# A change to a kernel

A Trainium2 kernel in raw Bass. Each change is traced through the code before it is run; then its result is given, and at the end why.

## The inputs

From the reference program:

~~~python
kernel_name = 'mk_decoder_preln_d2_seqx_r8_f08f6e'
~~~

The reference program's inputs, by name, type and shape:

~~~text
x: float32 [8, 128, 128]
ctx_768: float32 [8, 77, 96]
L0_attn_Wq: float32 [128, 1024]
L0_attn_Wkv: float32 [128, 2048]
L0_attn_Wo: float32 [1024, 128]
L0_attn_bo: float32 [128]
L0_attn_rel_emb: float32 [32, 16]
L0_xattn_Wq: float32 [128, 128]
L0_xattn_bq: float32 [128]
L0_xattn_Wk: float32 [96, 128]
L0_xattn_bk: float32 [128]
L0_xattn_Wv: float32 [96, 128]
L0_xattn_bv: float32 [128]
L0_xattn_Wo: float32 [128, 128]
L0_xattn_bo: float32 [128]
L0_ffn_gate_w: float32 [16, 128]
L0_ffn_expert_bias: float32 [16]
L0_ffn_w_gate: float32 [16, 128, 128]
L0_ffn_w_up: float32 [16, 128, 128]
L0_ffn_w_down: float32 [16, 128, 128]
L0_ffn_shared_gate_w: float32 [128, 128]
L0_ffn_shared_up_w: float32 [128, 128]
L0_ffn_shared_down_w: float32 [128, 128]
L1_attn_Wqkv: float32 [128, 384]
L1_attn_bqkv: float32 [384]
L1_attn_Wout: float32 [128, 128]
L1_attn_bout: float32 [128]
L1_attn_gamma: float32 [128]
L1_attn_beta: float32 [128]
L1_attn_W1: float32 [128, 512]
L1_attn_b1: float32 [512]
L1_attn_W2: float32 [512, 128]
L1_attn_b2: float32 [128]
L1_xattn_Wq: float32 [128, 128]
L1_xattn_bq: float32 [128]
L1_xattn_Wk: float32 [96, 128]
L1_xattn_bk: float32 [128]
L1_xattn_Wv: float32 [96, 128]
L1_xattn_bv: float32 [128]
L1_xattn_Wo: float32 [128, 128]
L1_xattn_bo: float32 [128]
L1_ffn_Wg: float32 [128, 8]
L1_ffn_W1: float32 [8, 128, 512]
L1_ffn_b1: float32 [8, 512]
L1_ffn_W2: float32 [8, 512, 128]
L1_ffn_b2: float32 [8, 128]
~~~

## The kernel

This version passes the check below. Parts that the changes do not touch are left out, as marked.

~~~python
from contextlib import ExitStack
import numpy as np
import concourse.bass as bass
from concourse import mybir
F32 = mybir.dt.float32
BF16 = mybir.dt.bfloat16
F32R = mybir.dt.float32r
ALU = mybir.AluOpType
ACT = mybir.ActivationFunctionType
AX = mybir.AxisListType.X
P = 128
B = 8
T = B * P
PAIRS = B // 2
PT2 = 2 * P
H = 16
DH0 = 64
DH = P // H
NKV = 77
CKV = 96
# ... lines 21 to 30 left out
NG = 4
HG = 4
VW = DH + 1
CLASSES = [(0, 2, 1, 0), (2, 4, 2, 256), (6, 4, 4, 512), (10, 4, 8, 640), (14, 2, 16, 704)]
KEYCOLS = sum(P // s for s in STRIDES)
BLOCKS = [(0, 128, 0, 1), (128, 128, 1, 1), (256, 128, 2, 2), (384, 128, 4, 2), (512, 128, 6, 4), (640, 80, 10, 6)]
def free(ap, dims):
    return bass.AP(tensor=ap.tensor, offset=ap.offset, ap=[list(ap.ap[0])] + [list(d) for d in dims])
def shape_constants():
    head = np.arange(P) // DH
    head_of = (head[:, None] == np.arange(H)[None, :]).astype(np.float32)
    own = np.zeros((P, H), np.float32)
    for _, rows, h0, nh in BLOCKS:
        at = 0
# ... lines 45 to 61 left out
    earlier = (np.arange(P)[:, None] < np.arange(P)[None, :]).astype(np.float32)
# ... lines 63 to 66 left out
def keep_busy(pe, bank, tables, count):
    pick, ident_bf = tables[:2]
    for _ in range(count):
        pe.matmul(bank[:, 0:4 * P], ident_bf[0:CKV, :], pick[:, 0:4, :], start=True, stop=True)
def program(nc, a, out, scratch, spread0):
    ctx = ExitStack()
    def tools(stack, tag):
        def sb(name, shape, dt=F32):
            return stack.enter_context(nc.sbuf_tensor(f"{tag}{name}", shape, dt))
# ... lines 76 to 80 left out
    sb, _, gsem = tools(ctx, "")
    x_all = sb("x_all", [P, B, P])
    xn_all = sb("xn_all", [P, B, P])
    xnT_all = sb("xnT_all", [P, T])
    consts = sb("consts", [P, 2 * P + 2 * H + E1 + HG])
    ident = consts[:, 0:P]
    earlier_f = consts[:, P:2 * P]
    head_of = consts[:, 2 * P:2 * P + H]
    own = consts[:, 2 * P + H:2 * P + 2 * H]
# ... lines 90 to 101 left out
    earlier = sb("earlier", [P, P], BF16)
# ... lines 103 to 111 left out
    tables = (pick, ident_bf, earlier, ones, gate_w, ebias, wg, b2, x_done, routing)
# ... lines 113 to 117 left out
    stats_done, mv_done, rstd_done, normed, turn_done, copied = (
# ... lines 119 to 122 left out
    HB = B // 2
# ... lines 124 to 175 left out
    def attention0():
        SC = float(DH0) ** -0.5
        GROUPS = 4 * B
        BLOCK = 4
        TURN, PV, DOWN, ADD, NORM = 2, 3, 4, 5, 6
# ... lines 181 to 205 left out
        def v_unit(g):
            return next(out_of(k)[1] for k, (what, j, of) in enumerate(fills)
                        if what == "v" and of == g // BLOCK and j == (g % BLOCK) // 2)
        def place(g):
            block, bb = divmod(g, BLOCK)
            half, hg = divmod(block, NG)
            return block, half, hg, bb
        with ExitStack() as st:
# ... lines 214 to 229 left out
            pT = [sb(f"pT{j}", [P, HG, P]) for j in range(2)]
# ... lines 231 to 238 left out
            sbk = ps("score", (P, 2, 512))
            tb = [ps(f"turn{j}", (P, HG, P)) for j in range(2)]
            pvf = ps("pv")
            pvb = pvf[:, 0:2 * P].rearrange("p (c q) -> p c q", c=2)
# ... lines 243 to 259 left out
            def scores():
                return sbk[:, :, 0:2 * P]
            def pairs(t):
                return t[:, :, :].rearrange("p (r c) k -> p r (c k)", r=2)
            @block.sync
            def _(sp):
# ... lines 266 to 271 left out
                sp.dma_start(wkv[:, 0:H * DH0], a["L0_attn_Wkv"][:, 0:H * DH0]).then_inc(S["ld_qk"], 16)
# ... lines 273 to 275 left out
                for hg in range(NG):
                    table = bass.AP(tensor=scratch.tensor, offset=2 * P * HG * hg, ap=[[1, P], [2 * P, HG], [1, P]])
                    sp.dma_start(reversed0[:, HG * hg:HG * hg + HG, :], table).then_inc(S["ld_bias0" if hg == 0 else "ld_bias1"], 16)
                    if hg == 0:
                        sp.dma_start(wkv[:, H * DH0:2 * H * DH0], a["L0_attn_Wkv"][:, H * DH0:2 * H * DH0]).then_inc(
# ... lines 281 to 301 left out
            def _(pe):
# ... lines 303 to 321 left out
                def fill(k_):
                    what, j, of = fills[k_]
                    bank = fb[k_ % 2]
# ... lines 325 to 333 left out
                    elif what == "v":
                        half, hg = divmod(of, NG)
                        if of == 0 and j == 0:
                            pe.wait_ge(S["ld_v"], 16)
                        for i in range(2):
                            b = HB * half + 2 * j + i
                            mm = pe.matmul(bank[:, 2 * P * i:2 * P * i + 2 * P], xnT_all[:, P * b:P * b + P],
                                           wkv[:, H * DH0 + 2 * P * hg:H * DH0 + 2 * P * hg + 2 * P], start=True, stop=True)
                    else:
                        half, hg = divmod(of, NG)
                        pe.wait_ge(copied, half + 1)
                        w = wq if what == "q" else wkv
                        c = 2 * hg + j
                        mm = pe.matmul(bank[:, :], w[:, P * c:P * c + P], xnT_all[:, HT * half:HT * half + HT],
# ... lines 348 to 356 left out
                for n in range(len(fills_at)):
                    if n < GROUPS:
                        of, half, hg, bb = place(n)
                        if bb == 0:
                            pe.wait_ge(S["qk_out"], needed("qk", of))
                        if n >= 1:
                            pe.wait_ge(S["biased"], n)
                        for pr in range(2):
                            for par in range(2):
                                at = slice(DH0 * par, DH0 * par + DH0)
# ... lines 367 to 372 stand in the diff
                        if g >= 2:
                            pe.wait_ge(S["turned_out"], g - 1)
                        else:
                            pe.wait_ge(S["vx_out"], 8)
                        for h in range(HG):
                            mm = pe.transpose(tb[g % 2][:, h, :], p[g % 3][:, h, :], ident)
                        mm.then_inc(S["turn_done"], 1)
                    for k_ in fills_at[n]:
                        fill(k_)
# ... lines 382 to 400 stand in the diff
                        pe.wait_ge(S["oT_out"], g + 1)
                        if half == 1 and hg == 0 and bb == 0:
                            pe.wait_ge(S["x_out"], HB)
                        if hg == NG - 1 and bb >= 1:
                            pe.wait_ge(S["x_out"], HB * half + bb)
                        for c in range(2):
                            mm = pe.matmul(yb[:, bb, :], oT[g % 2][:, c, :], wo[:, 2 * hg + c, :],
                                           start=(hg == 0 and bb == 0 and c == 0), stop=(hg == NG - 1 and c == 1),
# ... lines 409 to 411 left out
            def _(act):
# ... lines 413 to 420 left out
                act.preload_act_table(ACT.Exp)
                act.wait_ge(S["k_mm"], 1)
                act.activation(relT[:, :], p_rel, ACT.Copy).then_inc(S["rel_out"], 1)
# ... lines 424 to 431 left out
                def bias_out(hg):
                    act.wait_ge(S["ld_bias0" if hg == 0 else "ld_bias1"], 16 if hg == 0 else 16 * (NG - 1))
                    act.activation(free(bias0[:, HG * hg, :], [[P, 2], [2 * P, 2], [1, P]]),
                                   free(reversed0[:, HG * hg, P - 1:P], [[2 * P, 2], [P, 2], [-1, P]]),
                                   ACT.Copy).then_inc(S["bias_out"], 1)
                def fill_out(k_):
                    what, j, of = fills[k_]
                    bank = fb[k_ % 2]
# ... lines 440 to 442 left out
                    if what == "x":
                        width = P * len(j)
                        act.activation(xnT_all[:, P * j[0]:P * j[0] + width], bank[:, 0:width], ACT.Copy).then_inc(S["xT_out"], 1)
                    else:
                        if of >= 2:
                            act.wait_ge(S["scores_done"], BLOCK * (of - 1))
                        act.activation((q if what == "q" else k)[of % 2][:, j, :], bank[:, :], ACT.Copy).then_inc(S["qk_out"], 1)
# ... lines 450 to 454 left out
                for n in range(len(fills_at)):
                    g = n - 1
                    if 0 <= g < GROUPS:
                        act.wait_ge(S["max_done"], g + 1)
                        if g >= 3:
                            act.wait_ge(S["turn_done"], g - 2)
# ... lines 461 to 463 left out
                        done.then_inc(S["exp_done"], 1)
# ... lines 465 to 467 left out
                    if 0 <= g < GROUPS:
                        act.wait_ge(S["turn_done"], g + 1)
                        if g >= 2:
                            act.wait_ge(S["pv_done"], g - 1)
                        act.activation(pT[g % 2][:, :, :], tb[g % 2][:, :, :], ACT.Copy).then_inc(S["turned_out"], 1)
# ... lines 473 to 475 left out
            def _(dve):
                dve.memset(ctxT[CKV:CKV + 1, :], 1.0).then_inc(S["ones_set"], 1)
                for l in range(2):
                    dve.memset(vx[l][:, :, :, DH], 1.0).then_inc(S["ones_set"], 1)
# ... lines 480 to 489 left out
                for b in range(B):
                    dve.wait_ge(rstd_done, b // HB + 1)
                    dve.tensor_scalar(xn_all[:, b, :], x_all[:, b, :], mv[:, b, 0:1], rstd[:, b:b + 1],
                                      ALU.subtract, ALU.mult).then_inc(normed, 1)
                def context_values_out(c):
                    dve.wait_ge(S["vx_mm"], c + 1)
                    for l in range(2):
                        src = p_v[c].rearrange("p (b l h d) -> p b l h d", b=2, l=2, d=DH)[:, :, l, :, :]
                        dve.tensor_copy(vx[l][:, 2 * c:2 * c + 2, :, 0:DH], src).then_inc(S["vx_out"], 1)
                def fill_out(k_):
                    what, j, of = fills[k_]
# ... lines 501 to 503 left out
                    if of >= 2:
                        dve.wait_ge(S["pv_done"], BLOCK * (of - 2) + 2 * j + 2)
                    dve.tensor_copy(v[of % 2][:, 2 * j:2 * j + 2, :].rearrange("p b d -> p (b d)"),
                                    fb[k_ % 2][:, :]).then_inc(S["v_out"], 1)
                for k_ in range(len(FIRST)):
                    fill_out(k_)
                for n in range(len(fills_at)):
                    if n < GROUPS:
                        of, half, hg, bb = place(n)
                        dve.wait_ge(S["scores_done"], n + 1)
                        if n < HG:
                            dve.wait_ge(S["bias_out"], 1)
                        elif n < HG * NG:
                            dve.wait_ge(S["bias_out"], hg + 1)
                        if n >= 3:
                            dve.wait_ge(S["exp_done"], n - 2)
                        dve.scalar_tensor_tensor(out=pairs(s[n % 3]), in0=scores(), scalar=SC,
                                                 in1=bias0[:, HG * hg:HG * hg + HG, :].rearrange("p (r c) k -> p r (c k)", r=2),
                                                 op0=ALU.mult, op1=ALU.add).then_inc(S["biased"], 1)
# ... lines 523 to 542 left out
                        dve.tensor_copy(oT[g % 2][:, :, :], pvb).then_inc(S["oT_out"], 1)
                    g = n - ADD
                    if 0 <= g < GROUPS and place(g)[2] == NG - 1:
                        _, half, _, bb = place(g)
# ... lines 547 to 557 left out
                    if 0 <= g < GROUPS and place(g)[2] == NG - 1:
                        _, half, _, bb = place(g)
# ... lines 560 to 597 left out
    def cross_attention(l, loads=None):
        SC = float(DH) ** -0.5
        STEPS = 2 * B
        SLOTS = B + 2
        EXP, TURN, PV = 1, 2, 3
        OUT, BACK, NORM, SLOT, ADD, STATS = PV + 1, PV + 2, PV + 3, PV + 4, PV + 5, PV + 6
        WEIGHTS = TURN - EXP + 1
        KEEP = PV - TURN + 1
        END = 2 * SLOTS + SLOT
        bo = (bo_x0, bo_x1)[l]
        with ExitStack() as st:
# ... lines 609 to 612 left out
            pT = [sb(f"pT{j}", [NKV, 2, HG * P]) for j in range(KEEP)]
# ... lines 614 to 618 left out
            sbk = [ps(f"score{j}", (P, 2, 512)) for j in range(2)]
            tb = ps("turn", (P, 2, 512))
            ob = ps("pv", (P, 4 * P))
# ... lines 622 to 640 left out
            def scores(n):
                return sbk[n % 2][:, :, 0:HG * NKV].rearrange("p u (h k) -> p u h k", h=HG)
# ... lines 643 to 647 left out
            def _(pe):
# ... lines 649 to 654 left out
                for n in range(END):
# ... lines 656 to 666 left out
                    if n < STEPS:
# ... lines 668 to 670 left out
                        for u in range(2):
                            at = 32 * (2 * (n % 2) + u)
# ... lines 673 to 699 left out
                    if 0 <= k < STEPS:
# ... lines 701 to 704 left out
                        for u in range(2):
                            hg = 2 * (k % 2) + u
# ... lines 707 to 723 left out
            def _(act):
# ... lines 725 to 729 left out
                for n in range(END):
# ... lines 731 to 741 left out
                    if 0 <= k < STEPS:
# ... lines 743 to 745 left out
                        act.activation(p[k % WEIGHTS][:, :, :, :], s[k % 3][:, :, :, :], ACT.Exp,
                                       scale=SC).then_inc(S["exp_done"], 1)
# ... lines 748 to 772 left out
                            dve.tensor_reduce(m[n % 3][:, :, :], scores(n), AX, ALU.max).then_inc(S["max_done"], 1)
# ... lines 774 to 842 left out
def split_weights(dve, comb, experts, parts, rest, split, before=0):
# ... lines 844 to 854 left out
def mixture0(nc, tools, spread, x_all, xnT_all, consts, tables, w_hi, w_lo, w_split):
    ident = consts[:, 0:P]
    _, _, _, _, gate_w, ebias, _, _, _, routing = tables
    HALF = T // 2
    HB = B // 2
    SHARED = E0
    UNITS = [(SHARED, 0), (SHARED, 1)] + [(e, half) for half in range(2) for e in range(E0)]
# ... lines 862 to 866 left out
    with ExitStack() as st:
        sb, ps, sem = tools(st, "e0_")
        x_hi, x_lo = (sb(n, [P, T], F32R) for n in ("x_hi", "x_lo"))
        scores, sel, left, mask, comb = (sb(n, [P, B, E0]) for n in ("scores", "sel", "left", "mask", "comb"))
# ... lines 871 to 885 left out
        S = {n: sem(n) for n in names} | routing
# ... lines 887 to 890 left out
        def _(sp):
            for half in range(2):
# ... lines 893 to 896 left out
                for u in range(N):
                    e, of = UNITS[u]
# ... lines 899 to 906 left out
        def _(pe):
# ... lines 908 to 934 left out
            def y_turned(half):
# ... lines 936 to 941 left out
                mm.then_inc(S["turn_done"], 1)
# ... lines 943 to 960 left out
        def _(act):
            def high_part(u):
# ... lines 963 to 965 left out
                act.activation(h_hi[u % 2][:, :], h[u % 2][:, :], ACT.Copy).then_inc(S["hi_done"], 1)
            def combine_out(half):
                part = slice(HALF * half, HALF * half + HALF)
                act.wait_ge(S["wT_turned"], half + 1)
                act.activation(wT[:, part], rb[0:E0, :], ACT.Copy).then_inc(S["wT_ready"], 1)
            def y_out(half):
                act.wait_ge(S["y_done"], LAST_OF[half] + 1)
                act.activation(yT[half][:, :], yb[half][:, :], ACT.Copy).then_inc(S["yT_out"], 1)
            act.wait_ge(S["logits_done"], 1)
            act.activation(scores[:, :, :], logits, ACT.Sigmoid).then_inc(S["scored"], 1)
            for half in range(2):
                part = slice(HALF * half, HALF * half + HALF)
                act.activation(x_hi[:, part], xnT_all[:, part], ACT.Copy).then_inc(S["x_hi_done"], 1)
# ... lines 979 to 995 left out
        def _(pool):
            for u in range(ROUTED, N):
# ... lines 998 to 1002 left out
                pool.tensor_tensor(gc[k % 2][:, :], g[u % 2][:, :], c[k % NC][:, :], ALU.mult).then_inc(S["weighted"], 1)
        @block.vector
        def _(dve):
            for half in range(2):
                part = slice(HALF * half, HALF * half + HALF)
                dve.wait_ge(S["x_hi_done"], half + 1)
                dve.tensor_tensor(x_lo[:, part], xnT_all[:, part], x_hi[:, part].bitcast(F32),
                                  ALU.subtract).then_inc(S["x_lo_done"], 1)
            steps = [0]
            def own_values(*made):
                for ins in made:
                    ins.then_inc(S["step"], 1)
                steps[0] += len(made)
                dve.wait_ge(S["step"], steps[0])
            def route(half):
                mine = range(HB * half, HB * half + HB)
                at = slice(HB * half, HB * half + HB)
# ... lines 1020 to 1026 left out
                dve.scalar_tensor_tensor(out=comb[:, at, :], in0=mask[:, at, :], scalar=ROUTE_SCALE,
                                         in1=free(inv[:, HB * half:HB * half + 1], [[1, HB], [0, E0]]), op0=ALU.mult,
                                         op1=ALU.mult).then_inc(S["combined"], 1)
            def values(u):
                dve.wait_ge(S["up_done"], u + 1)
                if u >= 2:
                    dve.wait_ge(S["lo_done"], u - 1)
                if u < ROUTED:
                    dve.wait_ge(S["gated"], u + 1)
                    by = g[u % 2]
                else:
                    dve.wait_ge(S["weighted"], routed(u) + 1)
                    by = gc[routed(u) % 2]
                dve.tensor_tensor(h[u % 2][:, :], ub[u % 3][:, :], by[:, :], ALU.mult).then_inc(S["made"], 1)
            def low_part(u):
# ... lines 1042 to 1044 left out
                dve.tensor_tensor(h_lo[u % 2][:, :], h[u % 2][:, :], h_hi[u % 2][:, :].bitcast(F32),
                                  ALU.subtract).then_inc(S["lo_done"], 1)
            def add_out(half):
                dve.wait_ge(S["turn_done"], half + 1)
# ... lines 1049 to 1052 left out
            for u in range(N):
                values(u)
                low_part(u)
                if u == 1:
                    route(1)
                if u == LAST_OF[0] + LAG + 2:
                    add_out(0)
            add_out(1)
def attention1(nc, a, tools, layer_norm, x_all, xn_all, xnT_all, consts, rows, cols, eps_pow, tables):
    bout, b2, gamma, beta = (rows[:, k, :] for k in (2, 3, 4, 5))
    ident = consts[:, 0:P]
    head_of = consts[:, 2 * P:2 * P + H]
# ... lines 1065 to 1087 stand in the diff
        wout = sb("wout", [P, P])
# ... lines 1089 to 1096 stand in the diff
        vm = sb("vm", [P, B, H, DH + 1])
        s = [sb(f"s{j}", [P, SPLIT]) for j in range(4)]
        p = [sb(f"p{j}", [P, SPLIT]) for j in range(4)]
        pT = [sb(f"pT{j}", [P, 4, P]) for j in range(2)]
        m = sb("m", [P, 2, H])
        r = sb("r", [P, 2, H])
        o = sb("o", [P, B, P])
        oT = sb("oT", [P, T])
        y = sb("y", [P, B, P])
        hh = sb("hh", [P, B, P])
        hT = oT
        rl = keys_or_relu[:, 0:NF * T].rearrange("p (f t) -> p f t", f=NF)
# ... lines 1109 to 1113 left out
        def loads(sp):
            sp.dma_start(wqkv[:, :], a["L1_attn_Wqkv"]).then_inc(ld, 16)
            sp.dma_start(wout[:, :], a["L1_attn_Wout"]).then_inc(ld, 16)
            sp.dma_start(w1[:, :], a["L1_attn_W1"]).then_inc(ld, 16)
            sp.dma_start(w2[:, :, :], a["L1_attn_W2"].rearrange("(f p) d -> p f d", p=P)).then_inc(ld, 16)
        layer_norm("n3_", loads)
        with ExitStack() as st:
            _, ps, sem = tools(st, "b1_")
            sbk = [ps(f"score{j}") for j in range(4)]
# ... lines 1123 to 1141 stand in the diff
                for h in range(2):
                    for j in (1, 0):
# ... lines 1144 to 1196 stand in the diff
                for b in range(B):
                    pe.wait_ge(S["oT_out"], b // HB + 1)
                    pe.matmul(sbk[2 + b // HB][:, P * (b % HB):P * (b % HB) + P], oT[:, P * b:P * b + P],
                              wout[:, :], start=True, stop=True).then_inc(S["y_done"], 1)
                keep_busy(pe, tb[0].rearrange("p j t -> p (j t)"), tables, 16)
                for h in range(2):
                    pe.wait_ge(S["h_ready"], h + 1)
                    for b in range(HB * h, HB * h + HB):
                        mm = pe.transpose(tb[h][:, b % HB, :], hh[:, b, :], ident)
                    mm.then_inc(S["hT_done"], 1)
                    pe.wait_ge(S["hT_out"], h + 1)
                    for f in range(NF):
                        if h == 1:
                            pe.wait_ge(S["relu_done"], f + 1)
                        pe.matmul(sbk[f][:, :], w1[:, P * f:P * f + P], hT[:, HT * h:HT * h + HT],
                                  start=True, stop=True).then_inc(S["up_done"], 1)
                for h in range(2):
                    for b in range(HB * h, HB * h + HB):
                        for f in range(NF):
                            pe.wait_ge(S["relu_done"], NF * h + f + 1)
                            mm = pe.matmul(pv[h][:, P * (b % HB):P * (b % HB) + P], rl[:, f, P * b:P * b + P], w2[:, f, :],
                                           start=(f == 0), stop=(f == NF - 1))
                    mm.then_inc(S["down_done"], 1)
                keep_busy(pe, tb[0].rearrange("p j t -> p (j t)"), tables, 24)
# ... lines 1221 to 1265 stand in the diff
                                   bias=cols[:, 8:9]).then_inc(S["oT_out"], 1)
                for h in range(2):
                    act.wait_ge(S["hT_done"], h + 1)
                    act.wait_ge(S["y_done"], B)
                    act.activation(hT[:, HT * h:HT * h + HT], tb[h][:, :, :], ACT.Copy).then_inc(S["hT_out"], 1)
                    for f in range(NF):
                        act.wait_ge(S["up_done"], NF * h + f + 1)
                        act.activation(rl[:, f, HT * h:HT * h + HT], sbk[f][:, :], ACT.Relu,
# ... lines 1274 to 1285 stand in the diff
                    h = slice(HB * (k % 2), HB * (k % 2) + HB)
                    pool.wait_ge(S["var_ready"], k + 1)
# ... lines 1288 to 1334 stand in the diff
                        ins.then_inc(S["step"], 1)
                    steps[0] += len(made)
                    dve.wait_ge(S["step"], steps[0])
                def halves(ap):
                    return [ap[:, HB * h:HB * h + HB, :] for h in range(2)]
                def norm(k, h):
                    of_half = range(HB * h, HB * h + HB)
                    own_values(*[dve.bn_stats(st6[:, b, :], y[:, b, :]) for b in of_half])
# ... lines 1343 to 1346 left out
                    own_values(*[dve.tensor_scalar(y[:, b, :], y[:, b, :], mv[:, b, 0:1], rstd[:, b:b + 1],
                                                   ALU.subtract, ALU.mult) for b in of_half])
                    own_values(dve.tensor_tensor(ys[h], ys[h], free(gamma, [[0, HB], [1, P]]), ALU.mult))
                ys, hs, xs, ns = halves(y), halves(hh), halves(x_all), halves(xn_all)
                own_values(*[dve.tensor_tensor(ns[h], ns[h], free(bout, [[0, HB], [1, P]]), ALU.add) for h in range(2)])
                for h in range(2):
                    dve.wait_ge(S["y_done"], HB * (h + 1))
                    own_values(dve.tensor_tensor(ys[h], sbk[2 + h][:, :].rearrange("p (b d) -> p b d", d=P),
                                                 ns[h], ALU.add))
                for h in range(2):
                    norm(h, h)
                    dve.tensor_tensor(hs[h], ys[h], free(beta, [[0, HB], [1, P]]), ALU.add).then_inc(S["h_ready"], 1)
                dve.wait_ge(S["h_ready"], 2)
                own_values(*[dve.tensor_tensor(ns[h], hs[h], free(b2, [[0, HB], [1, P]]), ALU.add) for h in range(2)],
# ... lines 1361 to 1366 left out
def mixture1(nc, a, tools, cross_attention, x_all, xn_all, xnT_all, consts, tables):
    ident = consts[:, 0:P]
    rank = consts[:, 2 * P + 2 * H:2 * P + 2 * H + E1]
    pick, ident_bf, earlier, ones, _, _, wg, b2, x_done, routing = tables
    NF = FF // P
    with ExitStack() as top:
        sb, _, top_sem = tools(top, "m1_")
# ... lines 1374 to 1383 left out
        parts = sb("parts", [P, B, CKV], BF16)
# ... lines 1385 to 1402 left out
        with ExitStack() as st:
# ... lines 1404 to 1421 left out
            UNITS = 2 * E1
# ... lines 1423 to 1690 left out
~~~

## The check

Each version is built for the chip and then run in the instruction-level simulator with its race detector on. The run must end, and the outputs must be finite and agree with the reference within bounds. A version can fail by a data race, a semaphore race, a deadlock, NaN or inf, wrong values, a read of memory that it has not written, or a refusal by the build. The simulator fills memory that was never written with NaN and refuses most reads of bytes that still belong to an earlier tile.

## Change 1, to the kernel above

~~~diff
--- before.py
+++ after.py
@@ -367,6 +367,19 @@
                                 mm = pe.matmul(scores()[:, par, P * pr:P * pr + P], q[of % 2][at, pr, P * bb:P * bb + P],
                                                k[of % 2][at, pr, P * bb:P * bb + P], start=True, stop=True)
                         mm.then_inc(S["scores_done"], 1)
+                    g = n - PV
+                    if 0 <= g < GROUPS:
+                        of, half, hg, bb = place(g)
+                        pe.wait_ge(S["turned_out"], g + 1)
+                        pe.wait_ge(S["v_out"], v_unit(g))
+                        if g >= 1:
+                            pe.wait_ge(S["oT_out"], g)
+                        for pr in range(2):
+                            for par in range(2):
+                                at = DH0 * (2 * pr + par)
+                                mm = pe.matmul(pvb[DH0 * par:DH0 * par + DH0, pr, :], v[of % 2][:, bb, at:at + DH0],
+                                               pT[g % 2][:, 2 * par + pr, :], start=True, stop=True)
+                        mm.then_inc(S["pv_done"], 1)
                     g = n - TURN
                     if 0 <= g < GROUPS:
                         pe.wait_ge(S["normed"], g + 1)
@@ -382,19 +395,6 @@
                     if n < 2:
                         context_values(2 * n)
                         context_values(2 * n + 1)
-                    g = n - PV
-                    if 0 <= g < GROUPS:
-                        of, half, hg, bb = place(g)
-                        pe.wait_ge(S["turned_out"], g + 1)
-                        pe.wait_ge(S["v_out"], v_unit(g))
-                        if g >= 1:
-                            pe.wait_ge(S["oT_out"], g)
-                        for pr in range(2):
-                            for par in range(2):
-                                at = DH0 * (2 * pr + par)
-                                mm = pe.matmul(pvb[DH0 * par:DH0 * par + DH0, pr, :], v[of % 2][:, bb, at:at + DH0],
-                                               pT[g % 2][:, 2 * par + pr, :], start=True, stop=True)
-                        mm.then_inc(S["pv_done"], 1)
                     g = n - DOWN
                     if 0 <= g < GROUPS:
                         of, half, hg, bb = place(g)
@@ -1065,23 +1065,17 @@
     own = consts[:, 2 * P + H:2 * P + 2 * H]
     SC = float(DH) ** -0.5
     NF = FF // P
+    STEPS = 2 * B
     SPLIT = 512
     GROUPS = [[c for c in CLASSES if c[3] < SPLIT], [c for c in CLASSES if c[3] >= SPLIT]]
     GBLOCKS = [[k for k in BLOCKS if k[0] < SPLIT], [k for k in BLOCKS if k[0] >= SPLIT]]
     WIDTH = [SPLIT, KEYCOLS - SPLIT]
-    VALUES = [(0, 0, 2, 1, 1, 128, None), (0, 2, 4, 2, 2, 64, 0), (0, 6, 4, 4, 4, 32, 128), (0, 10, 4, 4, 8, 16, 256),
-              (64, 14, 2, 2, 16, 8, 320)]
+    V_AT = 2 * P
+    VALUES = [(0, 2, None, P), (2, 4, 0, P), (6, 4, P, P), (10, 6, 2 * P, 80)]
+    REPEATED = [(2, 2, 64, 0), (4, 4, 32, P), (4, 8, 16, 2 * P), (2, 16, 8, 2 * P + 64)]
     XK = 336
-    NGP = 4
-    NSH = 2 * len(CLASSES)
-    NTO = 6
-    EVAC, TURN, PV, NORM = 1, 2, 3, 4
     HB = B // 2
     HT = HB * P
-    def shifts(n):
-        return len(CLASSES) * ((n + 1) // 2) + len(GROUPS[0]) * ((n + 1) % 2)
-    def turns(n):
-        return 3 * ((n + 1) // 2) + (n + 1) % 2
     with ExitStack() as top:
         sb, _, top_sem = tools(top, "a1_")
         wqkv = sb("wqkv", [P, 3 * P])
@@ -1089,8 +1083,7 @@
         w1 = sb("w1", [P, FF])
         w2 = sb("w2", [P, NF, P])
         xk = sb("xk", [P, B, XK])
-        q = sb("q", [P, T + P])
-        qs = [sb(f"qs{j}", [P, P]) for j in range(2)]
+        q = sb("q", [P, T])
         kk = sb("kk", [P, T])
         keys_or_relu = sb("keys_or_relu", [P, B * KEYCOLS])
         kb = keys_or_relu[:, :].rearrange("p (b k) -> p b k", b=B)
@@ -1123,19 +1116,12 @@
             tb = [ps(f"turn{j}", (P, 4, P)) for j in range(2)]
             pv = [ps(f"pv{j}") for j in range(2)]
             ob = [k[:, 0:H * (DH + 1)].rearrange("p (h d) -> p h d", h=H) for k in pv]
-            names = ("vm_set", "xk_ready", "qk_done", "qk_out", "q_ready", "v_done", "v_out", "kb_done", "scores_done",
+            names = ("vm_set", "xk0_ready", "xk1_ready", "qk_done", "qk_out", "v_out", "kb_done", "scores_done",
                      "max_done", "shifted", "exp_done", "turn_done", "turned_out", "pv_done", "recip_done", "normed",
                      "oT_done", "oT_out", "y_done", "step", "var_ready", "rstd_ready", "h_ready", "hT_done", "hT_out",
                      "up_done", "relu_done", "down_done")
             S = {n: sem(n) for n in names}
             block = st.enter_context(nc.Block())
-            def pairs(engine, lag, body):
-                body(0, True, range(NGP))
-                with engine.Fori(1, PAIRS, 1) as i:
-                    body(i, False, range(NGP))
-                body(PAIRS, False, range(lag))
-            def here(first, last, g):
-                return (not first or g >= 0) and (not last or g < 0)
             @block.tensor
             def _(pe):
                 pe.wait_ge(ld, 64)
@@ -1144,53 +1130,53 @@
                         pe.matmul(sbk[2 * h + j][:, :], wqkv[:, P * j:P * j + P], xnT_all[:, HT * h:HT * h + HT],
                                   start=True, stop=True).then_inc(S["qk_done"], 1)
                 keep_busy(pe, pv[0], tables, 4)
-                for h in range(2):
-                    pe.wait_ge(S["xk_ready"], 4 * h + 4)
-                    for b in range(HB * h, HB * h + HB):
-                        for row, h0, nh, reps, _, keys, at in VALUES:
-                            lhs = xnT_all[:, P * b:P * b + P] if at is None else xk[:, b, at:at + reps * keys]
-                            mm = pe.matmul(tb[h][row:row + reps * keys, b % HB, DH * h0:DH * (h0 + nh)], lhs,
-                                           wqkv[:, 2 * P + DH * h0:2 * P + DH * (h0 + nh)], start=True, stop=True)
-                    mm.then_inc(S["v_done"], 1)
-                keep_busy(pe, pv[0], tables, 10)
-                def body(i, first, steps):
-                    last = isinstance(i, int) and i == PAIRS
-                    for n in steps:
-                        if not last:
-                            b, g = divmod(n, 2)
-                            pe.wait_ge(S["kb_done"], NSH * i + shifts(n))
-                            if g == 0:
-                                pe.wait_ge(S["q_ready"], 2 * i + b + 1)
-                            if not first:
-                                pe.wait_ge(S["shifted"], NSH * i + shifts(n - 4))
-                            else:
-                                pe.wait_ge(S["qk_out"], 4)
-                            pe.matmul(sbk[n][:, 0:WIDTH[g]], qs[b][:, :],
-                                      kb[:, bass.ds(2 * i + b, 1), SPLIT * g:SPLIT * g + WIDTH[g]], start=True,
-                                      stop=True).then_inc(S["scores_done"], 1)
-                        k = n - TURN
-                        if here(first, last, k):
-                            g = k % 2
-                            pe.wait_ge(S["exp_done"], NGP * i + k + 1)
-                            if first and k < 2:
-                                pe.wait_ge(S["v_out"], 6)
-                            else:
-                                pe.wait_ge(S["turned_out"], NTO * i + turns(k - 2))
-                            for j, (col, n_rows, _, _) in enumerate(GBLOCKS[g]):
-                                at = col - SPLIT * g
-                                mm = pe.transpose(tb[g][0:n_rows, j, :], p[k % 4][:, at:at + n_rows], ident)
-                            mm.then_inc(S["turn_done"], 1)
-                        k = n - PV
-                        if here(first, last, k):
-                            b, g = divmod(k, 2)
-                            pe.wait_ge(S["turned_out"], NTO * i + turns(k))
-                            if g == 0 and not (first and b < 2):
-                                pe.wait_ge(S["normed"], 2 * i + b - 1)
-                            for j, (_, n_rows, h0, nh) in enumerate(GBLOCKS[g]):
-                                mm = pe.matmul(ob[b % 2][:, h0:h0 + nh, :], pT[g][0:n_rows, j, :],
-                                               vm[0:n_rows, bass.ds(2 * i + b, 1), h0:h0 + nh, :], start=True, stop=True)
-                            mm.then_inc(S["pv_done"], 1)
-                pairs(pe, PV, body)
+                def values(b):
+                    pe.wait_ge(S[f"xk{b // HB}_ready"], 4)
+                    if b >= 2:
+                        pe.wait_ge(S["v_out"], b - 1)
+                    for h0, nh, at, n_rows in VALUES:
+                        lhs = xnT_all[:, P * b:P * b + P] if at is None else xk[:, b, at:at + n_rows]
+                        pe.matmul(sbk[(2 * b + 1) % 4][0:n_rows, V_AT + DH * h0:V_AT + DH * (h0 + nh)], lhs,
+                                       wqkv[:, 2 * P + DH * h0:2 * P + DH * (h0 + nh)], start=True, stop=True)
+                def scores(n):
+                    b, g = divmod(n, 2)
+                    if n < 4:
+                        pe.wait_ge(S["qk_out"], 2 if n < 2 else 4)
+                    else:
+                        pe.wait_ge(S["shifted"], n - 3)
+                    if g == 1:
+                        values(b)
+                    pe.wait_ge(S["kb_done"], len(CLASSES) * b + (len(GROUPS[0]) if g == 0 else len(CLASSES)))
+                    mm = pe.matmul(sbk[n % 4][:, 0:WIDTH[g]], q[:, P * b:P * b + P], kb[:, b, SPLIT * g:SPLIT * g + WIDTH[g]],
+                                   start=True, stop=True)
+                    mm.then_inc(S["scores_done"], 1)
+                def weights_turned(n):
+                    g = n % 2
+                    pe.wait_ge(S["exp_done"], n + 1)
+                    if n >= 2:
+                        pe.wait_ge(S["turned_out"], n - 1)
+                    for j, (col, n_rows, _, _) in enumerate(GBLOCKS[g]):
+                        at = col - SPLIT * g
+                        mm = pe.transpose(tb[g][0:n_rows, j, :], p[n % 4][:, at:at + n_rows], ident)
+                    mm.then_inc(S["turn_done"], 1)
+                def outputs(n):
+                    b, g = divmod(n, 2)
+                    pe.wait_ge(S["turned_out"], n + 1)
+                    if g == 0:
+                        pe.wait_ge(S["v_out"], b + 1)
+                        if b >= 2:
+                            pe.wait_ge(S["normed"], b - 1)
+                    for j, (_, n_rows, h0, nh) in enumerate(GBLOCKS[g]):
+                        mm = pe.matmul(ob[b % 2][:, h0:h0 + nh, :], pT[g][0:n_rows, j, :], vm[0:n_rows, b, h0:h0 + nh, :],
+                                       start=True, stop=True)
+                    mm.then_inc(S["pv_done"], 1)
+                for n in range(STEPS + 2):
+                    if n < STEPS:
+                        scores(n)
+                    if 1 <= n <= STEPS:
+                        weights_turned(n - 1)
+                    if n >= 2:
+                        outputs(n - 2)
                 for b in range(B):
                     pe.wait_ge(S["normed"], b + 1)
                     pe.transpose(sbk[b // HB][:, P * (b % HB):P * (b % HB) + P], o[:, b, :], ident).then_inc(S["oT_done"], 1)
@@ -1221,45 +1207,38 @@
             @block.scalar
             def _(act):
                 act.preload_act_table(ACT.Exp)
-                for h in range(2):
-                    for _, _, _, reps, stride, keys, at in VALUES[1:]:
+                def repeated(h, of):
+                    for reps, stride, keys, at in of:
                         act.activation(free(xk[:, HB * h, at:at + 1], [[XK, HB], [keys, reps], [1, keys]]),
                                        free(xnT_all[:, HT * h:HT * h + 1], [[P, HB], [0, reps], [stride, keys]]),
-                                       ACT.Copy).then_inc(S["xk_ready"], 1)
+                                       ACT.Copy).then_inc(S[f"xk{h}_ready"], 1)
+                def exponentials(n):
+                    act.wait_ge(S["shifted"], n + 1)
+                    if n >= 4:
+                        act.wait_ge(S["turn_done"], n - 3)
+                    act.activation(p[n % 4][:, 0:WIDTH[n % 2]], s[n % 4][:, 0:WIDTH[n % 2]], ACT.Exp,
+                                   scale=SC).then_inc(S["exp_done"], 1)
+                def weights_out(n):
+                    act.wait_ge(S["turn_done"], n + 1)
+                    if n >= 2:
+                        act.wait_ge(S["pv_done"], n - 1)
+                    if n % 2 == 0:
+                        act.activation(pT[0][:, :, :], tb[0][:, :, :], ACT.Copy).then_inc(S["turned_out"], 1)
+                    else:
+                        act.activation(pT[1][:, 0, :], tb[1][:, 0, :], ACT.Copy)
+                        act.activation(pT[1][0:80, 1, :], tb[1][0:80, 1, :], ACT.Copy).then_inc(S["turned_out"], 1)
+                for h in range(2):
                     for k, j in enumerate((1, 0)):
                         act.wait_ge(S["qk_done"], 2 * h + k + 1)
                         act.activation((q, kk)[j][:, HT * h:HT * h + HT], sbk[2 * h + j][:, :], ACT.Identity,
                                        bias=cols[:, 6 + j:7 + j]).then_inc(S["qk_out"], 1)
-                act.wait_ge(S["qk_out"], 4)
-                act.wait_ge(S["vm_set"], 3)
-                act.activation(qs[0][:, :], q[:, 0:P], ACT.Copy).then_inc(S["q_ready"], 1)
-                def body(i, first, steps):
-                    last = isinstance(i, int) and i == PAIRS
-                    for n in steps:
-                        if not last:
-                            b, g = divmod(n, 2)
-                            if g == 0:
-                                act.wait_ge(S["scores_done"], NGP * i + n + 1)
-                                act.activation(qs[1 - b][:, :], q[:, bass.ds(PT2 * i + P * (b + 1), P)],
-                                               ACT.Copy).then_inc(S["q_ready"], 1)
-                            act.wait_ge(S["shifted"], NSH * i + shifts(n))
-                            if not first:
-                                act.wait_ge(S["turn_done"], NGP * i + n - 3)
-                            act.activation(p[n][:, 0:WIDTH[g]], s[n][:, 0:WIDTH[g]], ACT.Exp,
-                                           scale=SC).then_inc(S["exp_done"], 1)
-                        k = n - EVAC
-                        if here(first, last, k):
-                            g = k % 2
-                            act.wait_ge(S["turn_done"], NGP * i + k + 1)
-                            if not first or k >= 2:
-                                act.wait_ge(S["pv_done"], NGP * i + k - 1)
-                            if g == 0:
-                                act.activation(pT[0][:, :, :], tb[0][:, :, :], ACT.Copy).then_inc(S["turned_out"], 1)
-                            else:
-                                for j, (_, n_rows, _, _) in enumerate(GBLOCKS[1]):
-                                    act.activation(pT[1][0:n_rows, j, :], tb[1][0:n_rows, j, :],
-                                                   ACT.Copy).then_inc(S["turned_out"], 1)
-                pairs(act, EVAC, body)
+                for n in range(STEPS + 1):
+                    if n < STEPS:
+                        exponentials(n)
+                    if n >= 1:
+                        weights_out(n - 1)
+                    if n in (2, 4):
+                        repeated(1, REPEATED[n - 2:n])
                 for h in range(2):
                     act.wait_ge(S["oT_done"], HB * (h + 1))
                     act.activation(oT[:, HT * h:HT * h + HT], sbk[h][:, :], ACT.Identity,
@@ -1274,12 +1253,12 @@
                                        bias=cols[:, 9 + f:10 + f]).then_inc(S["relu_done"], 1)
             @block.gpsimd
             def _(pool):
-                pool.wait_ge(S["qk_out"], 4)
-                with pool.Fori(0, B, 1) as b:
+                for b in range(B):
+                    pool.wait_ge(S["qk_out"], 2 * (b // HB) + 1)
                     for h0, nh, stride, col in CLASSES:
                         keys = P // stride
-                        dst = free(kb[:, bass.ds(b, 1), col:col + nh * keys], [[keys, nh], [1, keys]])
-                        pool.tensor_tensor(dst, free(kk[:, bass.ds(P * b, P)], [[0, nh], [stride, keys]]),
+                        dst = free(kb[:, b, col:col + nh * keys], [[keys, nh], [1, keys]])
+                        pool.tensor_tensor(dst, free(kk[:, P * b:P * b + P], [[0, nh], [stride, keys]]),
                                            free(head_of[:, h0:h0 + nh], [[1, nh], [0, keys]]),
                                            ALU.mult).then_inc(S["kb_done"], 1)
                 for k in range(4):
@@ -1288,47 +1267,52 @@
                     pool.tensor_tensor(rstd[:, h], var[:, h], eps_pow[:, h], ALU.pow).then_inc(S["rstd_ready"], 1)
             @block.vector
             def _(dve):
-                dve.memset(q[:, T:T + P], 0.0).then_inc(S["vm_set"], 1)
+                for reps, stride, keys, at in REPEATED:
+                    dve.tensor_copy(free(xk[:, 0, at:at + 1], [[XK, HB], [keys, reps], [1, keys]]),
+                                    free(xnT_all[:, 0:1], [[P, HB], [0, reps], [stride, keys]])).then_inc(S["xk0_ready"], 1)
                 dve.memset(vm[:, :, :, :], 0.0).then_inc(S["vm_set"], 1)
+                dve.wait_ge(S["vm_set"], 1)
+                dve.tensor_copy(vm[:, :, :, DH], free(own, [[0, B], [1, H]])).then_inc(S["vm_set"], 1)
                 dve.wait_ge(S["vm_set"], 2)
-                dve.tensor_copy(vm[:, :, :, DH], free(own, [[0, B], [1, H]])).then_inc(S["vm_set"], 1)
-                for h in range(2):
-                    dve.wait_ge(S["v_done"], h + 1)
-                    for r0, r1, h0, h1 in ((0, P, 0, 10), (0, 64, 10, 14), (64, 80, 14, 16)):
-                        src = tb[h][r0:r1, :, DH * h0:DH * h1].rearrange("p b (h d) -> p b h d", d=DH)
-                        dve.tensor_tensor(vm[r0:r1, HB * h:HB * h + HB, h0:h1, 0:DH], src,
-                                          free(own[r0:r1, h0:h1], [[0, HB], [1, h1 - h0], [0, DH]]),
-                                          ALU.mult).then_inc(S["v_out"], 1)
-                def body(i, first, steps):
-                    last = isinstance(i, int) and i == PAIRS
-                    for n in steps:
-                        if not last:
-                            b, g = divmod(n, 2)
-                            before = shifts(n - 1)
-                            dve.wait_ge(S["scores_done"], NGP * i + n + 1)
-                            for h0, nh, stride, col in GROUPS[g]:
-                                keys, c0 = P // stride, col - SPLIT * g
-                                dve.tensor_reduce(m[:, b, h0:h0 + nh],
-                                                  free(sbk[n][:, c0:c0 + nh * keys], [[keys, nh], [1, keys]]),
-                                                  AX, ALU.max).then_inc(S["max_done"], 1)
-                            if not first:
-                                dve.wait_ge(S["exp_done"], NGP * i + n - 3)
-                            for k, (h0, nh, stride, col) in enumerate(GROUPS[g]):
-                                keys, c0 = P // stride, col - SPLIT * g
-                                dve.wait_ge(S["max_done"], NSH * i + before + k + 1)
-                                dve.tensor_tensor(free(s[n][:, c0:c0 + nh * keys], [[keys, nh], [1, keys]]),
-                                                  free(sbk[n][:, c0:c0 + nh * keys], [[keys, nh], [1, keys]]),
-                                                  free(m[:, b, h0:h0 + nh], [[1, nh], [0, keys]]),
-                                                  ALU.subtract).then_inc(S["shifted"], 1)
-                        b, g = divmod(n - NORM, 2)
-                        if g == 1 and here(first, last, b):
-                            dve.wait_ge(S["pv_done"], NGP * i + 2 * b + 2)
-                            dve.reciprocal(r[:, b % 2, :], ob[b % 2][:, :, DH]).then_inc(S["recip_done"], 1)
-                            dve.wait_ge(S["recip_done"], 2 * i + b + 1)
-                            dve.tensor_tensor(o[:, bass.ds(2 * i + b, 1), :].rearrange("p b (h d) -> p (b h) d", d=DH),
-                                              ob[b % 2][:, :, 0:DH],
-                                              free(r[:, b % 2, :], [[1, H], [0, DH]]), ALU.mult).then_inc(S["normed"], 1)
-                pairs(dve, NORM, body)
+                seen = [0]
+                def shift(n):
+                    b, g = divmod(n, 2)
+                    bank = sbk[n % 4]
+                    parts = [(h0, nh, P // stride, col - SPLIT * g) for h0, nh, stride, col in GROUPS[g]]
+                    dve.wait_ge(S["scores_done"], n + 1)
+                    for h0, nh, keys, c0 in parts:
+                        dve.tensor_reduce(m[:, b % 2, h0:h0 + nh], free(bank[:, c0:c0 + nh * keys], [[keys, nh], [1, keys]]),
+                                          AX, ALU.max).then_inc(S["max_done"], 1)
+                    if n >= 4:
+                        dve.wait_ge(S["exp_done"], n - 3)
+                    for h0, nh, keys, c0 in parts:
+                        seen[0] += 1
+                        dve.wait_ge(S["max_done"], seen[0])
+                        ins = dve.tensor_tensor(free(s[n % 4][:, c0:c0 + nh * keys], [[keys, nh], [1, keys]]),
+                                                free(bank[:, c0:c0 + nh * keys], [[keys, nh], [1, keys]]),
+                                                free(m[:, b % 2, h0:h0 + nh], [[1, nh], [0, keys]]),
+                                                ALU.subtract)
+                    ins.then_inc(S["shifted"], 1)
+                def values_out(b):
+                    dve.wait_ge(S["scores_done"], 2 * b + 2)
+                    for n_rows, h0, h1 in ((P, 0, 10), (80, 10, 16)):
+                        src = sbk[(2 * b + 1) % 4][0:n_rows, V_AT + DH * h0:V_AT + DH * h1].rearrange("p (h d) -> p h d", d=DH)
+                        ins = dve.tensor_tensor(vm[0:n_rows, b, h0:h1, 0:DH], src,
+                                                free(own[0:n_rows, h0:h1], [[1, h1 - h0], [0, DH]]), ALU.mult)
+                    ins.then_inc(S["v_out"], 1)
+                def normalised(b):
+                    dve.wait_ge(S["pv_done"], 2 * b + 2)
+                    dve.reciprocal(r[:, b % 2, :], ob[b % 2][:, :, DH]).then_inc(S["recip_done"], 1)
+                    dve.wait_ge(S["recip_done"], b + 1)
+                    dve.tensor_tensor(o[:, b, :].rearrange("p (h d) -> p h d", d=DH), ob[b % 2][:, :, 0:DH],
+                                      free(r[:, b % 2, :], [[1, H], [0, DH]]), ALU.mult).then_inc(S["normed"], 1)
+                for n in range(STEPS + 3):
+                    if n < STEPS:
+                        shift(n)
+                        if n % 2 == 1:
+                            values_out(n // 2)
+                    if n >= 4 and n % 2 == 0:
+                        normalised(n // 2 - 2)
                 steps = [0]
                 def own_values(*made):
                     for ins in made:
~~~

### Trace

1. Hunks in order.
- attention0, PE: the PV block (`pvb`, `pv_done`) moves ahead of TURN, fills and `context_values`.
- attention1 constants: new `VALUES`, `REPEATED`, `V_AT = 256`; `q` shrinks to `[P, T]`; `qs` goes.
- Names: `xk_ready` splits in two; `q_ready` and `v_done` go; `pairs` and `here` go.
- PE: loop unrolled to 16 steps; values now land in `sbk[(2b+1)%4]`.
- ACT: half 1 of `xk`, exponentials, `pT` copies.
- Pool: `kb` per b, gated by half.
- DVE: half 0 of `xk`, `vm`, `shift`, `values_out`, `normalised`.

2. attention0: can the earlier PV wait for something that PE issues later? At n = 3, PV takes g = 0 and waits `turned_out >= 1`. Its transpose was issued at n = 2, and scores(3) is already queued. At a middle n = 10, g = 7 needs transpose 7 from n = 9 and `oT_out >= 7`, which follows PV(6) at n = 9. At n = 34, g = 31 follows transpose 31 from n = 33. `vx_out >= 8` belongs to TURN at n = 2 and 3; all four `context_values` calls come at n = 0 and 1.

3. Does `v_out >= v_unit(g)` still hold without the fills of the same n? `fills_at` is left out, as are the lines that place ACT's `turned_out` copy among its fills. A v unit first placed at the very n of its use would now hang. At n = 3 block 0 is used, and DVE drains `FIRST` before the loop, but the list itself is unseen. No printed line shows a cycle; this stays a residual risk.

4. attention1 shapes. `REPEATED` gives 2*64 at 0, 4*32 at 128, 4*16 at 256 and 2*8 at 320, ending at 336 = `XK`. `VALUES` reads 0:128, 128:256 and 256:336 (80 rows). Head ranges 0-1, 2-5, 6-9 and 10-15 match `BLOCKS`. Joining heads 10-15 over 80 rows adds cross products, which `own` multiplies. The passing code already copies the same `own` columns into `vm[..., DH]` for all rows as the denominator selector, so zeros there are needed already.

5. Do values and scores share a bank safely? Scores g = 1 use columns 0:208 and values 256:384, under 512 fp32. All matmuls have `start=True` and none accumulates; the Trainium skill's PSUM page says that flag clears bits over the bank, not data. DVE reads only after `scores_done`, incremented by the scores matmul that follows the values. Matmuls complete in program order by the TensorE page, so values are in too.

6. Bank reuse: n = 1 waits `qk_out >= 2` (banks 1 and 0 evacuated); n = 2 and 3 wait 4. n = 5 reuses bank 1: `shifted >= 2` gives shift(1), and `v_out >= 1` gives values_out(0), both ahead of values(2). n = 15 waits `shifted >= 12` and `v_out >= 6`, that is, values_out(5) on bank 3. Every earlier reader is covered.

7. Counts. `GROUPS[0]` has 2 classes, so `kb_done` is 5b+2 or 5b+5, matching five Pool increments per b. Pool waits `qk_out >= 1` for b < 4 and 3 after; ACT's order is kk0, q0, kk1, q1, so both counts mean kk is written. `max_done` is counted cumulatively by `seen`. `xk0_ready` gets 4 from DVE. `xk1_ready` gets 2 at ACT n = 2 and 2 at n = 4; values(4) at PE n = 9 waits 4, long after ACT can reach n = 4.

8. Slots. `s[n%4]` waits `exp_done >= n-3`; `p[n%4]` waits `turn_done >= n-3`; `tb[g]` waits `turned_out >= n-1`; `pT[g]` waits `pv_done >= n-1`. Each covers the previous user. ACT's odd copy has two instructions and only the second increments; ACT is strict FIFO in the PSUM page, and likewise DVE's `shifted` and `v_out`. A same-engine read after write would need its own wait: `m` has `max_done`, `r` has `recip_done`; the `vm` memset, ahead of later DVE writes, has `vm_set`. `tb[1]` rows 80:128 of block 1 are never read in the attention loop, since the copy takes 0:80.

9. Is there a cycle? PE n = 3: scores(3), transposes of 2 (need exp 3, hence shift(2)), outputs(1). PE n = 4 needs `shifted >= 1`. PE n = 6: outputs(4) needs `normed >= 1`; DVE does normalised(0) at n = 4 after shift(4), whose scores PE issued at n = 4. It also needs `v_out >= 3`, from values_out(2) after shift(5). ACT n: exp(n) needs scores(n), which PE issues before transposes(n-1). Last: PE n = 17 does outputs(15); DVE n = 18 does normalised(7). No wait points forward.

10. The tail writes `sbk[0]` and `sbk[1]`. outputs(15) waited `turned_out >= 16`, hence every shift; outputs(14) waited `v_out >= 8`, hence all value reads. The later users of `pv` follow `normed >= 8`. PE reads `vm` after `v_out >= b+1`, with the memset and the `own` copy earlier on DVE and waited for.

11. Removed waits: `vm_set >= 3` guarded the padded tail of `q`, which no longer exists. `xnT_all` is read by DVE at block start as ACT did before; its writer sits in `layer_norm`, ahead of this block, in left-out lines. Operands are legal: Pool touches only SBUF, and each DVE instruction has at most one PSUM input.

12. Weighing: attention1 closes on every count. The riskiest new access there is the value write beside scores in one bank, closed by `pe.wait_ge(S["v_out"], b - 1)` with the `shifted` wait. The residue is the unseen fill placement of step 3, which would show as a hang. The forecast is a pass.

Verdict before the run: it passes the check (chance of passing: 77 in 100).

### Result

The version passed the check. It also gave the right result on a Trainium2 chip.

## Why change 1 passed

A near version failed with a data race:

~~~text
PsumBankConflict: PSUM bank conflict (core 0): DVE READ(b1_score1) and the earlier PE WRITE(b1_score1) both use PSUM bank 1, partitions 0-31, and nothing orders them: the earlier instruction is PE instruction #1320 and engine DVE is only synchronized with PE instructions through #1316.
Prior Instruction I-4412 :  PE Matmult out=[dt.float32@b1_score1_set+336:[[512, 80], [1, 48]]] in=[dt.float32@a1_wqkv_set+336:[[384, 128], [1, 48]], dt.float32@a1_xk_set+256:[[2688, 128], [1, 80]]] start_tensor_calc=True stop_tensor_calc=True tile_size=(128, 128) tile_position=(0, 0)  update:S[b1_v_done]++1
[cut]
~~~

From that version to this one (the hunks that bear on the fault; one other is left out):

~~~diff
--- before.py
+++ after.py
@@ -1131,23 +1131,24 @@
                                   start=True, stop=True).then_inc(S["qk_done"], 1)
                 keep_busy(pe, pv[0], tables, 4)
+                def values(b):
+                    pe.wait_ge(S[f"xk{b // HB}_ready"], 4)
+                    if b >= 2:
+                        pe.wait_ge(S["v_out"], b - 1)
+                    for h0, nh, at, n_rows in VALUES:
+                        lhs = xnT_all[:, P * b:P * b + P] if at is None else xk[:, b, at:at + n_rows]
+                        pe.matmul(sbk[(2 * b + 1) % 4][0:n_rows, V_AT + DH * h0:V_AT + DH * (h0 + nh)], lhs,
+                                       wqkv[:, 2 * P + DH * h0:2 * P + DH * (h0 + nh)], start=True, stop=True)
                 def scores(n):
                     b, g = divmod(n, 2)
-                    pe.wait_ge(S["kb_done"], len(CLASSES) * b + (len(GROUPS[0]) if g == 0 else len(CLASSES)))
                     if n < 4:
                         pe.wait_ge(S["qk_out"], 2 if n < 2 else 4)
                     else:
                         pe.wait_ge(S["shifted"], n - 3)
-                        if g == 1:
-                            pe.wait_ge(S["v_out"], b - 1)
+                    if g == 1:
+                        values(b)
+                    pe.wait_ge(S["kb_done"], len(CLASSES) * b + (len(GROUPS[0]) if g == 0 else len(CLASSES)))
                     mm = pe.matmul(sbk[n % 4][:, 0:WIDTH[g]], q[:, P * b:P * b + P], kb[:, b, SPLIT * g:SPLIT * g + WIDTH[g]],
                                    start=True, stop=True)
                     mm.then_inc(S["scores_done"], 1)
-                def values(b):
-                    pe.wait_ge(S[f"xk{b // HB}_ready"], 4)
-                    for h0, nh, at, n_rows in VALUES:
-                        lhs = xnT_all[:, P * b:P * b + P] if at is None else xk[:, b, at:at + n_rows]
-                        mm = pe.matmul(sbk[(2 * b + 1) % 4][0:n_rows, V_AT + DH * h0:V_AT + DH * (h0 + nh)], lhs,
-                                       wqkv[:, 2 * P + DH * h0:2 * P + DH * (h0 + nh)], start=True, stop=True)
-                    mm.then_inc(S["v_done"], 1)
                 def weights_turned(n):
                     g = n % 2
@@ -1173,6 +1174,4 @@
                     if n < STEPS:
                         scores(n)
-                        if n % 2 == 1:
-                            values(n // 2)
                     if 1 <= n <= STEPS:
                         weights_turned(n - 1)
@@ -1296,5 +1295,5 @@
                     ins.then_inc(S["shifted"], 1)
                 def values_out(b):
-                    dve.wait_ge(S["v_done"], b + 1)
+                    dve.wait_ge(S["scores_done"], 2 * b + 2)
                     for n_rows, h0, h1 in ((P, 0, 10), (80, 10, 16)):
                         src = sbk[(2 * b + 1) % 4][0:n_rows, V_AT + DH * h0:V_AT + DH * h1].rearrange("p (h d) -> p h d", d=DH)
~~~

The riskiest place is bank `sbk[(2 * b + 1) % 4]`, which now holds both the odd-step scores (columns 0:208) and the values (columns 256:384). PE writes both; DVE reads both.

In the near version `scores(n)` came first and its matmul raised `scores_done`; `values(n // 2)` then wrote the same bank under `v_done`. `shift` waited only `scores_done`, so DVE could read `b1_score1` while PE still wrote it. The message shows this: the earlier write starts at element 336 with 48 columns and 80 rows, which is the last entry of `VALUES` (256 + 8*10), updating `b1_v_done`, and DVE is synchronised only through PE #1316, four instructions before #1320. Four value matmuls follow the scores, so #1316 is likely the scores matmul.

Here `if g == 1: values(b)` stands before the scores matmul, which alone carries `scores_done`. The PSUM page states that matmuls complete in program order, so that count covers the value writes. `values_out` waits `scores_done >= 2 * b + 2`. Reuse is held by `shifted >= n - 3` and `v_out >= b - 1`, both ahead of the writes.

The deciding rule, that two engines on one bank and quadrant need an order even at disjoint columns, comes from the PSUM page and the message.

The trace in hindsight. The forecast was right. Step 5 decided it: the scores matmul "that follows the values" carries the increment; step 6 closed reuse.

Step 10 holds as well: the later users of `pv` follow `normed >= 8`, and `keep_busy(pe, pv[0], tables, 4)` comes before the attention loop, so it is not one of them.

Step 3 rested on the left-out `fills_at`, and step 11 on left-out lines of `layer_norm`. The pass settles step 3's doubt: the printed waits are met with the unseen fill placement, in the simulator and on the chip.

To carry over. When two matmul products share a PSUM bank and quadrant, check that the reading engine's wait covers the last PE write there, as an increment on that write or on a later matmul does, or that the later write itself waits for the read; without one of these, a wait that covers merely the write of the columns it reads is not enough.
